# A change to a kernel

A Trainium2 kernel in raw Bass for eight cores. Each change is traced through the code before it is run; then its result is given, and at the end why.

## The inputs

From the reference program:

~~~python
kernel_name = 'mk_macaron_d2_jaxref_r8_dd94d2'
~~~

The reference program's inputs, by name, type and shape, before any split over the cores:

~~~text
L0_attn_x_bld: float32 [16, 512, 128]
L0_attn_Wq: float32 [128, 16, 64]
L0_attn_Wkv_down: float32 [128, 32]
L0_attn_Wk_up: float32 [32, 16, 64]
L0_attn_Wv_up: float32 [32, 16, 64]
L0_attn_Wout: float32 [16, 64, 128]
L0_ffn_gate_w: float32 [128, 8]
L0_ffn_gate_b: float32 [8]
L0_ffn_expert_w: float32 [8, 128, 128]
L0_ffn_expert_b: float32 [8, 128]
L1_attn_w_qkv: float32 [128, 3072]
L1_attn_w_out: float32 [1024, 128]
L1_attn_b_out: float32 [128]
L1_attn_w_th: float32 [16, 16]
L1_ffn_prototypes: float32 [32, 128]
L1_ffn_B: float32 [32, 16, 128]
L1_ffn_A: float32 [32, 128, 16]
L1_ffn_bias: float32 [32, 128]
L1_ffn_temp: float32 []
~~~

## The kernel

This version passes the check below. Parts that the changes do not touch are left out, as marked.

~~~python
import concourse.bass as bass
from concourse import mybir
from contextlib import ExitStack
F32 = mybir.dt.float32
BF16 = mybir.dt.bfloat16
F32R = mybir.dt.float32r
ALU = mybir.AluOpType
ACT = mybir.ActivationFunctionType
AX = mybir.AxisListType
P = 128
CORES = 8
NB, L, D = 16 // CORES, 512, 128
NT = L // P
H, HD = 16, 64
# ... lines 15 to 18 left out
LD = 32
NPROTO, RANK = 32, 16
NR = NPROTO * RANK
# ... lines 22 to 32 left out
def keep_warm(nc, m, bank, n):
    for _ in range(n):
        nc.tensor.matmul(bank[:, 0:P], m.ident[:, :], m.ident[:, :], start=True, stop=True)
class Signal:
    def __init__(self, nc, name, per=1):
        self.sem, self.per = nc.alloc_semaphore(name), per
    def at(self, use, k=None):
        return use * self.per + (self.per if k is None else k)
class Chain(Signal):
# ... lines 42 to 46 left out
class Side:
# ... lines 48 to 62 left out
class Norm:
# ... lines 64 to 80 left out
    def vector_sums(self, dve, u):
        nc = self.nc
        dve.wait_ge(self.bn_done.sem, self.bn_done.at(u))
        nc.vector.tensor_tensor(self.sums[:, 0, :], self.st[:, :, 1], self.st[:, :, 4], ALU.add)
        nc.vector.tensor_tensor(self.sums[:, 1, :], self.st[:, :, 1], self.st[:, :, 4], ALU.subtract)
        nc.vector.scalar_tensor_tensor(self.sums[:, 2, :], self.st[:, :, 2], EPS * D, self.st[:, :, 5],
                                       ALU.add, ALU.add).then_inc(self.sums_done.sem, 1)
# ... lines 88 to 93 left out
    def vector_var(self, dve, u):
        nc = self.nc
        dve.wait_ge(self.diff_done.sem, self.diff_done.at(u))
        nc.vector.scalar_tensor_tensor(self.var_eps[:, :], self.sums[:, 2, :], 1.0 / D, self.sums[:, 3, :],
                                       ALU.mult, ALU.add).then_inc(self.stats_done.sem, 1)
# ... lines 99 to 128 left out
class MoeHead:
    LOW_AT, HIGH_AT, LOW_OUT, HIGH_OUT, PAIR_AT, ADD_AT = (27, 41, 52, 56), (34, 40, 47, 54), (29, 46, 53, 57), (34, 40, 47, 56), (41, 43, 56, 57), (57, 57, 62, 62)
class Moe:
    TICKS = 65
    WARM = (1, 1, 5, 2)
    LOW_AT, HIGH_AT, LOW_OUT, HIGH_OUT, PAIR_AT, ADD_AT = (26, 44, 50, 59), (33, 41, 47, 55), (31, 46, 54, 61), (37, 44, 49, 55), (43, 51, 53, 59), (48, 53, 59, 64)
    def __init__(self, nc, sb, m):
# ... lines 136 to 141 left out
        self.wT = sb("moe_wT", [P, P])
# ... lines 143 to 149 left out
        self.wt_ps, self.wt_sb, self.bias_ps = s("weightsT"), s("weightsT_copied"), s("bias_product")
        self.y_low, self.y_high = s("low_experts", NT), s("high_experts", NT)
        self.parts, self.pairs, self.summed, self.done = s("parts", NT), s("pairs_summed", NT), s("parts_summed", NT), s("x_added", NT)
        self.gate = Chain(nc, "moe_gate_steps", 5)
        self.mix = Chain(nc, "moe_mix_steps", 4 * NT + 1)
    def on(self, use):
        return MoeHead if use == 0 else self
    def mixed(self, use, k):
        return self.mix.at(use, 4 * (k + 1) + (k > 0))
    def vector(self, dve):
        nc, m, norm = self.nc, self.m, self.norm
        lg, ex, small, w, gate, mix = self.lg, self.ex, self.small, self.w, self.gate, self.mix
        def add_low(use, b, k, e):
            if e == 0:
                dve.wait_ge(self.y_low.sem, self.y_low.at(use, k + 1))
            xk = m.x[:, b * NT + k, :]
            if mix.count:
                dve.wait_ge(mix.sem, mix.count)
            nc.vector.scalar_tensor_tensor(xk, m.side[0][:, e * D:(e + 1) * D], w[:, k, e:e + 1], xk,
                                           ALU.mult, ALU.add).then_inc(mix.sem, 1)
            mix.step()
        def tick(use, b, t):
            if t == 0:
# ... lines 173 to 175 left out
                else:
                    dve.wait_ge(self.done.sem, self.done.at(use - 1))
# ... lines 178 to 203 left out
            elif t == 25:
                dve.wait_ge(gate.sem, gate.step())
                nc.vector.tensor_reduce(small[:, 3, :], lg[:, :, :], AX.X, ALU.add).then_inc(gate.sem, 1)
# ... lines 207 to 214 left out
            for k in range(NT):
                if t == self.on(use).LOW_OUT[k]:
# ... lines 217 to 219 left out
                elif self.on(use).LOW_OUT[k] < t < self.on(use).LOW_OUT[k] + 4:
                    add_low(use, b, k, t - self.on(use).LOW_OUT[k])
            if t == 38:
# ... lines 223 to 225 left out
                nc.vector.tensor_tensor(xb, xb, m.side[0].rearrange("p (k o) -> p k o", o=D), ALU.add).then_inc(mix.sem, 1)
                mix.step()
        return tick
    def scalar(self, act):
# ... lines 230 to 241 left out
        def tick(use, b, t):
# ... lines 243 to 250 left out
            elif t == 31:
                act.wait_ge(self.wt_ps.sem, self.wt_ps.at(use))
                nc.scalar.copy(self.wT[:, :], m.side[1][:, 0:P]).then_inc(self.wt_sb.sem, 1)
            for k in range(NT):
                if t == self.on(use).HIGH_OUT[k]:
                    part_high(use, k, (4, 5))
                elif t == self.on(use).HIGH_OUT[k] + 1:
                    part_high(use, k, (6, 7))
        return tick
    def pool(self, pool):
        nc, m = self.nc, self.m
        def add_pairs(use, k):
            q = k % 2
            pool.wait_ge(self.parts.sem, self.parts.at(use, k + 1))
            nc.gpsimd.tensor_tensor(self.sum2[:, q], self.part[:, q, 0:2], self.part[:, q, 2:4], ALU.add).then_inc(self.pairs.sem, 1)
            pool.wait_ge(self.pairs.sem, self.pairs.at(use, k + 1))
            if k == 0 and use:
                pool.wait_ge(self.done.sem, self.done.at(use - 1))
            nc.gpsimd.tensor_tensor(self.total[:, k], self.sum2[:, q, 0], self.sum2[:, q, 1], ALU.add).then_inc(self.summed.sem, 1)
        def add_high(use, b, k):
            pool.wait_ge(self.mix.sem, self.mixed(use, k) + (k == 0))
            pool.wait_ge(self.summed.sem, self.summed.at(use, k + 1))
            xk = m.x[:, b * NT + k, :]
            nc.gpsimd.tensor_tensor(xk, xk, self.total[:, k], ALU.add).then_inc(self.done.sem, 1)
        def tick(use, b, t):
            if t == 5:
                self.norm.pool_rstd(pool, use)
            for k in range(NT):
                if t == self.on(use).PAIR_AT[k]:
                    add_pairs(use, k)
                if t == self.on(use).ADD_AT[k]:
                    add_high(use, b, k)
        return tick
    def tensor(self, pe):
        nc, m, norm = self.nc, self.m, self.norm
        def experts(k, half, signal):
            nc.tensor.matmul(m.side[half], self.xnT[:, k * P:(k + 1) * P], m.expert_w[:, half * L:(half + 1) * L],
                             start=True, stop=True).then_inc(signal.sem, 1)
        def tick(use, b, t):
            if t == 12:
                if use in m.side_free_for_moe:
                    pe.wait_ge(*m.side_free_for_moe[use])
                norm.tensor(pe, use, m.side[0])
            elif t == 16:
                pe.wait_ge(norm.out.sem, norm.out.at(use))
                if use == 0:
                    pe.wait_ge(*m.gate_loaded)
                nc.tensor.matmul(m.side[1][:, 0:NT * NE].rearrange("p (k e) -> p k e", e=NE), m.ident[:, :], bc(m.gate_b[:, :], 1, NT),
                                 start=True, stop=False, skip_group_check=True)
                for k in range(NT):
                    last = nc.tensor.matmul(m.side[1][:, k * NE:(k + 1) * NE], self.xnT[:, k * P:(k + 1) * P],
                                            m.gate_w[:, :], start=False, stop=(k == NT - 1), skip_group_check=True)
                last.then_inc(self.logits.sem, 1)
            elif t == 29:
                pe.wait_ge(self.w_done.sem, self.w_done.at(use))
                nc.tensor.transpose(m.side[1][:, 0:P], self.w[:, :, :].rearrange("p k e -> p (k e)"),
                                    m.ident[:, :]).then_inc(self.wt_ps.sem, 1)
            elif t == 36:
                pe.wait_ge(self.wt_sb.sem, self.wt_sb.at(use))
                pe.wait_ge(self.mix.sem, self.mixed(use, 0))
                if use == 0:
                    pe.wait_ge(m.expert_b_loaded, 16 * NT)
                nc.tensor.matmul(m.side[0], self.wT[:, :], m.expert_b[:, :, :].rearrange("p k o -> p (k o)"),
                                 start=True, stop=True).then_inc(self.bias_ps.sem, 1)
            for k in range(NT):
                if t == self.on(use).LOW_AT[k]:
                    if k:
                        pe.wait_ge(self.mix.sem, self.mixed(use, k - 1) + (k == 1))
                    else:
                        keep_warm(nc, m, m.side[0], self.WARM[use])
                        if use == 0:
                            pe.wait_ge(*m.first_loaded)
                    experts(k, 0, self.y_low)
                if t == self.on(use).HIGH_AT[k]:
                    if k:
                        pe.wait_ge(self.parts.sem, self.parts.at(use, k))
                    else:
# ... lines 328 to 333 stand in the diff
    WEIGH_AT, DOWN_AT, TURN_AT, BACK_AT, UP_AT = (42, 48, 52, 56), (36, 46, 48, 54), (47, 50, 55, 57), (45, 60, 62, 63), (56, 58, 61, 62)
    def __init__(self, nc, sb, m):
        self.nc, self.m = nc, m
        self.norm = Norm(nc, sb, m, "proto")
        t = lambda name: sb("proto_" + name, [P, NT, NPROTO])
        self.x2 = sb("proto_x2", [P, NT])
        self.d2, self.eq, self.rest, self.key = t("d2"), t("eq"), t("rest"), t("key")
        self.first, self.second, self.w = t("first"), t("second"), t("w")
        self.dist = sb("proto_dist", [P, 2, NT])
        self.small = sb("proto_small", [P, 10, NT])
        self.wT = sb("proto_wT", [P, P])
        self.hw = sb("proto_hw", [P, 2, NPROTO, RANK])
        self.hwT = sb("proto_hwT", [P, NR // P, L])
        self.squares_out = self.hwT[:, 0, :].rearrange("p (k d) -> p k d", d=D)
        self.xnT = sb("proto_xnT", [P, L])
        s = lambda name, per=1: Signal(nc, "proto_" + name, per)
        self.cross, self.sq, self.pair_done, self.dist_done = s("cross_products"), s("xn_squares"), s("two_smallest"), s("distances")
        self.gap, self.e_done, self.w_done = s("distance_gap"), s("second_exp"), s("weights")
# ... lines 352 to 363 stand in the diff
        nc, m, norm = self.nc, self.m, self.norm
        d2, eq, key, first, second, small, top = self.d2, self.eq, self.key, self.first, self.second, self.small, self.top
        def smallest(value, onehot, at, done, i):
            v, kmax = small[:, at, :], small[:, at + 1, :]
            dve.wait_ge(top.sem, top.step()) if i else None
            if i == 0:
                nc.vector.tensor_reduce(v, value, AX.X, ALU.min).then_inc(top.sem, 1)
            elif i == 1:
                nc.vector.tensor_tensor(eq[:, :, :], value, bc(v, 2, NPROTO), ALU.is_equal).then_inc(top.sem, 1)
            elif i == 2:
                nc.vector.tensor_tensor(key[:, :, :], eq[:, :, :], bc(m.rank_back[:, :], 1, NT), ALU.mult).then_inc(top.sem, 1)
            elif i == 3:
                nc.vector.tensor_reduce(kmax, key[:, :, :], AX.X, ALU.max).then_inc(top.sem, 1)
            else:
                nc.vector.tensor_tensor(onehot, key[:, :, :], bc(kmax, 2, NPROTO), ALU.is_equal).then_inc(done.sem, 1)
        def weigh(use, k):
            dve.wait_ge(self.h.sem, self.h.at(use, k + 1))
            if k >= 2:
                dve.wait_ge(self.ht.sem, self.ht.at(use, k - 1))
            nc.vector.tensor_tensor(self.hw[:, k % 2], self.down_bank(use, k).rearrange("p (n r) -> p n r", r=RANK),
                                    bc(self.w[:, k, :], 2, RANK), ALU.mult).then_inc(self.hw_done.sem, 1)
        def add(use, b):
            dve.wait_ge(self.o.sem, self.o.at(use))
            xb = m.x[:, b * NT:(b + 1) * NT, :]
            nc.vector.tensor_tensor(xb, xb, m.side[0].rearrange("p (k o) -> p k o", o=D), ALU.add).then_inc(self.done.sem, 1)
        def tick(use, b, t):
            if t == 0:
                if use and use != self.LAST:
                    dve.wait_ge(self.done.sem, self.done.at(use - 1))
                dve.wait_ge(*m.x_for_proto[use])
                norm.vector_partials(use, b, (NT - 1,) if use == self.LAST else (0, 1))
            elif t == 1:
                if use != self.LAST:
                    norm.vector_partials(use, b, (2, 3))
            elif t == 2:
                norm.vector_sums(dve, use)
            elif t == 3:
                norm.vector_mean(dve, use)
            elif t == 4:
                norm.vector_var(dve, use)
            elif t in (9, 10):
                norm.vector_apply(dve, use, b, ((0, 1), (2, 3))[t - 9])
                if t == 10 and use == self.LAST:
                    add(use - 1, b - 1)
            elif 20 <= t < 25:
                if t == 20:
                    dve.wait_ge(self.near.sem, self.near.at(use))
                    top.begin(use)
                smallest(d2[:, :, :], first[:, :, :], 0, top, t - 20)
            elif t == 25:
                dve.wait_ge(top.sem, top.step())
                nc.vector.scalar_tensor_tensor(self.rest[:, :, :], first[:, :, :], BIG, d2[:, :, :], ALU.mult, ALU.add).then_inc(top.sem, 1)
            elif 26 <= t < 31:
                if t == 26:
                    dve.wait_ge(top.sem, top.step())
                smallest(self.rest[:, :, :], second[:, :, :], 2, self.pair_done, t - 26)
            elif t == 34:
                dve.wait_ge(self.dist_done.sem, self.dist_done.at(use))
                nc.vector.tensor_tensor(small[:, 4, :], self.dist[:, 1, :], self.dist[:, 0, :], ALU.subtract).then_inc(self.gap.sem, 1)
            elif t == 37:
                dve.wait_ge(self.pair_done.sem, self.pair_done.at(use))
                dve.wait_ge(self.e_done.sem, self.e_done.at(use))
                nc.vector.tensor_scalar(small[:, 6, :], small[:, 5, :], 2.0, 2.0, ALU.mult, ALU.add).then_inc(top.sem, 1)
            elif t == 38:
                nc.vector.tensor_tensor(second[:, :, :], second[:, :, :], bc(small[:, 5, :], 2, NPROTO), ALU.mult).then_inc(top.sem, 1)
            elif t == 39:
                dve.wait_ge(top.sem, top.step())
                nc.vector.reciprocal(small[:, 7, :], small[:, 6, :]).then_inc(top.sem, 1)
            elif t == 40:
                dve.wait_ge(top.sem, top.step())
                nc.vector.tensor_tensor(first[:, :, :], first[:, :, :], second[:, :, :], ALU.add).then_inc(top.sem, 1)
                top.step()
# ... lines 436 to 447 stand in the diff
        def square(use, ks):
            for k in ks:
                last = nc.scalar.activation(self.squares_out[:, k, :], self.norm.xn[:, k, :], ACT.Square,
                                            accum_out=self.x2[:, k:k + 1])
            if k == NT - 1:
                last.then_inc(self.sq.sem, 1)
        def tick(use, b, t):
            if t in (11, 12) and use != self.LAST:
                act.wait_ge(self.norm.xn_done.sem, self.norm.xn_done.at(use))
                square(use, ((0, 1), (2, 3))[t - 11])
            elif t == 14:
                if use == self.LAST:
                    act.wait_ge(self.norm.xn_done.sem, self.norm.xn_done.at(use))
                    act.wait_ge(self.o.sem, self.o.at(use - 1))
                    square(use, (0,))
                self.norm.scalar(act, use, self.norm_bank(use), self.xnT[:, :])
                if use == self.LAST:
                    square(use, (1, 2, 3))
            elif t == 18:
                act.wait_ge(self.sq.sem, self.sq.at(use))
                act.wait_ge(self.cross.sem, self.cross.at(use))
                for k in range(NT):
                    last = nc.scalar.activation(self.d2[:, k, :], m.side[1][:, k * NPROTO:(k + 1) * NPROTO], ACT.Relu,
                                                bias=self.x2[:, k:k + 1], scale=-2.0)
                last.then_inc(self.near.sem, 1)
            elif t == 35:
                act.wait_ge(self.gap.sem, self.gap.at(use))
                nc.scalar.activation(self.small[:, 5, :], self.small[:, 4, :], ACT.Exp, scale=m.neg_inv_t[:, 0:1]).then_inc(self.e_done.sem, 1)
# ... lines 476 to 483 stand in the diff
        return tick
    def pool(self, pool):
        nc, m = self.nc, self.m
        def tick(use, b, t):
            if t == 5:
                self.norm.pool_rstd(pool, use)
            elif t == 22:
                pool.wait_ge(self.top.sem, self.top.at(use, 1))
                nc.gpsimd.tensor_tensor(self.dist[:, 0, :], self.small[:, 0, :], m.half[:, 0, :], ALU.pow)
            elif t == 29:
                pool.wait_ge(self.top.sem, self.top.at(use, 7))
                nc.gpsimd.tensor_tensor(self.dist[:, 1, :], self.small[:, 2, :], m.half[:, 1, :], ALU.pow).then_inc(self.dist_done.sem, 1)
        return tick
    def tensor(self, pe):
        nc, m, norm = self.nc, self.m, self.norm
        def down(use, k):
            if k and use != self.LAST:
                pe.wait_ge(self.hw_done.sem, self.hw_done.at(use, k))
            nc.tensor.matmul(self.down_bank(use, k), self.xnT[:, k * P:(k + 1) * P], m.BT[:, :, :].rearrange("p c r -> p (c r)"),
                             start=True, stop=True).then_inc(self.h.sem, 1)
        def turn(use, k):
            pe.wait_ge(self.hw_done.sem, self.hw_done.at(use, k + 1))
# ... lines 506 to 517 stand in the diff
                last = nc.tensor.matmul(m.side[0][:, k * D:(k + 1) * D], self.hwT[:, q, k * P:(k + 1) * P], m.AT[:, q, :],
                                        start=False, stop=(k == NT - 1 and q == NR // P - 1), skip_group_check=True)
            if k == NT - 1:
                last.then_inc(self.o.sem, 1)
        def tick(use, b, t):
            if t == 12:
                norm.tensor(pe, use, self.norm_bank(use))
            elif t == 16:
                pe.wait_ge(norm.out.sem, norm.out.at(use))
                nc.tensor.matmul(m.side[1][:, 0:P].rearrange("p (k n) -> p k n", n=NPROTO), m.ident[:, :], bc(m.proto_sq[:, :], 1, NT),
                                 start=True, stop=False, skip_group_check=True)
                for k in range(NT):
                    last = nc.tensor.matmul(m.side[1][:, k * NPROTO:(k + 1) * NPROTO], self.xnT[:, k * P:(k + 1) * P],
# ... lines 531 to 555 stand in the diff
    WARM_FIRST, WARM = 9, (5, 3, 4, 0, 0, 6, 8, 0, 3, 0, 2)
    ACT_AT = (18, 27, 28, 28, 31, 36, 36, 49, 57, 58, 65)
    def __init__(self, nc, m, a, latent, weights):
        self.nc, self.m, self.a, self.weights = nc, m, a, weights
        sem = lambda name: nc.alloc_semaphore("prep_" + name)
        self.cleared, self.filled, self.ident_ready = sem("cleared"), sem("filled"), sem("ident_ready")
        self.causal_ready, self.rows_cleared = sem("masks_causal"), sem("masks_cleared")
        self.window_steps, self.masks_ready = sem("window_steps"), sem("masks_ready")
        self.made, self.copied = sem("made"), sem("copied")
        self.first_loaded, self.latent_loaded, self.proto_loaded = sem("first_weights_loaded"), sem("latent_weights_loaded"), sem("proto_weights_loaded")
        p = latent.p[:, :, :, :].rearrange("p u j k -> p (u j k)")
        pT = latent.pT[:, :, :, :].rearrange("p u k q -> p (u k q)")
        at = 0
        def carve(flat, rows, n):
            nonlocal at
            at += n
            return flat[0:rows, at - n:at]
        self.wq0 = carve(p, P, NC * P).rearrange("p (c n) -> p c n", c=NC)
        self.wku = carve(p, LD, NC * P).rearrange("p (c n) -> p c n", c=NC)
        self.wvu = carve(p, LD, NC * P).rearrange("p (c n) -> p c n", c=NC)
        self.wo0 = carve(p, P, NC * D).rearrange("p (c n) -> p c n", c=NC)
        self.T0q = carve(p, P, NC * P).rearrange("p (c n) -> p c n", c=NC)
        self.T0k = carve(p, P, NC * LD).rearrange("p (c n) -> p c n", c=NC)
        self.T0v = carve(p, P, NC * LD).rearrange("p (c n) -> p c n", c=NC)
        self.Bn = carve(p, P, NR).rearrange("p (c n) -> p c n", n=P)
        at = 0
        self.An = carve(pT, P, NR)
        self.protos = carve(pT, NPROTO, P)
        self.causal = carve(pT, P, P)
        self.window = carve(pT, P, 2 * HG * KW).rearrange("p (a h k) -> p a h k", a=2, h=HG)
        self.back = carve(pT, P, NPROTO).bitcast(mybir.dt.int32)
        self.gate_loaded = nc.alloc_semaphore("prep_gate_weights_loaded")
        self.gate_loads = [
            (m.gate_w[:, :], a["gate_w"]),
            (m.gate_b[:, :], a["gate_b"].partition_broadcast(P)),
        ]
        self.first_loads = [
            (m.expert_w[:, :].rearrange("d (e o) -> d e o", o=D), a["expert_w"].rearrange("e d o -> d e o")),
        ]
        self.latent_loads = [
            (self.wq0.rearrange("p c n -> p (c n)"), a["Wq0"].rearrange("d h k -> d (h k)")),
            (self.wku.rearrange("p c n -> p (c n)"), a["Wk_up"].rearrange("d h k -> d (h k)")),
            (self.wvu.rearrange("p c n -> p (c n)"), a["Wv_up"].rearrange("d h k -> d (h k)")),
            (self.wo0, a["Wout0"].rearrange("h k o -> (h k) o").rearrange("(c p) o -> p c o", p=P)),
            (m.Wdown[:, :].rearrange("d (r c) -> d r c", c=LD), bc(a["Wkv_down"], 1, HG)),
        ]
        self.proto_loads = [
            (self.protos, a["prototypes"]),
            (self.Bn, a["Bf"].rearrange("n r i -> (n r) i").rearrange("(c p) i -> p c i", p=P)),
            (self.An.rearrange("o (n r) -> o n r", r=RANK), a["Af"].rearrange("n o r -> o n r")),
# ... lines 606 to 611 left out
        self.proto_transposes = [(m.protoT[:, :], [self.protos], self.all_proto),
                                 (m.BT[:, :, :], [self.Bn[:, c, :] for c in range(NR // P)], self.all_proto),
                                 (m.AT[:, :, :], [self.An[:, c * P:(c + 1) * P] for c in range(NR // P)], self.all_proto)]
# ... lines 615 to 618 left out
    def bank(self, n):
        return self.m.main[n % len(self.m.main)]
    def sync(self, sp):
        m, a = self.m, self.a
        x_view = lambda b: a["x_in"][b].rearrange("(k p) d -> p k d", p=P)
        sp.dma_start(m.x[:, 0:NT, :], x_view(0)).then_inc(m.x_loaded[0], 16)
        for dst, src in self.gate_loads:
            sp.dma_start(dst, src).then_inc(self.gate_loaded, 16)
        for dst, src in self.first_loads:
            sp.dma_start(dst, src).then_inc(self.first_loaded, 16)
        for dst, src in self.latent_loads:
            sp.dma_start(dst, src).then_inc(self.latent_loaded, 16)
        sp.wait_ge(self.cleared, 2)
        for k in range(NT):
            sp.dma_start(m.expert_b[32 * k:32 * k + NE, k, :], a["expert_b"]).then_inc(m.expert_b_loaded, 16)
        for b in range(1, NB):
            sp.dma_start(m.x[:, b * NT:(b + 1) * NT, :], x_view(b)).then_inc(m.x_loaded[b], 16)
        for dst, src in self.proto_loads:
            sp.dma_start(dst, src).then_inc(self.proto_loaded, 16)
        for dst, src in self.weights.loads(a):
            sp.dma_start(dst, src).then_inc(self.weights.loaded.sem, 16)
        for k in range(NT):
            sp.dma_start(m.proto_b[32 * k:32 * k + NPROTO, k, :], a["bias1"]).then_inc(m.proto_b_loaded, 16)
    def pool(self, pool, side):
# ... lines 643 to 646 left out
        nc.gpsimd.memset(m.proto_b[:, :, :], 0.0).then_inc(self.cleared, 1)
# ... lines 648 to 681 left out
    def scalar(self, act, side):
        nc, m = self.nc, self.m
        def copy_transposes(n, group):
            dst, srcs, _ = group
            act.wait_ge(self.made, n + 1)
            rows = sum(x.shape[0] for x in srcs)
            src = self.bank(n)[:, 0:rows]
# ... lines 689 to 695 left out
        def copy_outputs(n, s):
            act.wait_ge(self.made, n + 1)
            for j in (s, s + 2):
                rows = slice(j * LD, (j + 1) * LD)
                last = nc.scalar.copy(m.Wvo0[rows, :, :], self.bank(n)[rows, :].rearrange("p (g o) -> p g o", o=D))
# ... lines 701 to 714 left out
    def tensor(self, pe, side):
        nc, m = self.nc, self.m
        def free(n):
            if n >= len(m.main):
                pe.wait_ge(self.copied, n - len(m.main) + 1)
            return self.bank(n)
        def transpose(n, group):
            _, srcs, loaded = group
            bank, rows = free(n), srcs[0].shape[0]
            keep_warm(nc, m, bank, self.WARM[n])
            pe.wait_ge(*loaded)
            for j, src in enumerate(srcs):
                last = nc.tensor.transpose(bank[:, j * rows:(j + 1) * rows], src, m.ident[0:rows, 0:rows])
            last.then_inc(self.made, 1)
        def queries(n, s):
            k, bank = slice(s * HD, (s + 1) * HD), free(n)
            keep_warm(nc, m, bank, self.WARM[n])
# ... lines 732 to 735 left out
        def outputs(n, s):
            k, bank = slice(s * HD, (s + 1) * HD), free(n)
            keep_warm(nc, m, bank, self.WARM[n])
# ... lines 739 to 745 left out
        keep_warm(nc, m, self.bank(0), self.WARM_FIRST)
# ... lines 747 to 760 left out
class Weights:
# ... lines 762 to 782 left out
    def needs(self, n):
        kind, w, q = self.GROUPS[n]
        if kind == "VO":
            return 1 + self.GROUPS.index(("T", 0, q))
        return 1 + self.GROUPS.index(("T", 0, 4)) if kind == "first" else 0
# ... lines 788 to 840 left out
class Fold:
# ... lines 842 to 853 left out
    def vector(self, dve):
        nc, m = self.nc, self.m
        def tick(use, b, t):
            x, y = m.temp[:, 0:1], m.temp[:, 1:2]
            if t == 0:
                dve.wait_ge(*m.weights_loaded)
                dve.wait_ge(*m.prepared)
                nc.vector.tensor_reduce(m.row_mask[:, :], m.ident[:, :].rearrange("p (g l) -> p l g", l=DL),
                                        AX.X, ALU.add).then_inc(self.mask_done.sem, 1)
# ... lines 863 to 880 left out
    def tensor(self, pe):
        nc, m = self.nc, self.m
        def mix(n):
# ... lines 884 to 888 left out
            nc.tensor.matmul(m.side[(n + 1) % 2], m.kron[:, :, :].rearrange("p h l -> p (h l)"),
                             m.rows[:, n * L:(n + 1) * L], start=True, stop=True).then_inc(self.products.sem, 1)
        def tick(use, b, t):
# ... lines 892 to 895 left out
            elif t in self.MIX_AT:
                mix(self.MIX_AT.index(t))
        return tick
    def scalar(self, act):
        nc, m = self.nc, self.m
        def tick(use, b, t):
# ... lines 902 to 904 left out
            elif t == self.IN_AT:
                act.wait_ge(self.rows_out.sem, 16)
                act.dma_start(m.rows[:, :], self.per_g.rearrange("g (l e) o -> (g l) (e o)", l=DL)).then_inc(self.rows_in.sem, 16)
# ... lines 908 to 910 left out
            elif t - 1 in self.MIX_AT:
                n = self.MIX_AT.index(t - 1)
# ... lines 913 to 923 left out
class Latent:
    NU = NT * NG
    UNITS = NB * NU
# ... lines 927 to 935 left out
    WARM = (3, 7)
# ... lines 937 to 970 left out
    def allocate(self, sb):
        self.norm = Norm(self.nc, sb, self.m, "latent")
        self.xnT = sb("latent_xnT", [P, NB, L])
# ... lines 974 to 976 left out
        self.latS = sb("latent_stack", [P, NB, L], F32R)
        self.lat = sb("lat", [P, NB, NT, LD])
# ... lines 979 to 984 left out
        self.psS, self.psJ = self.m.main[0:self.SBANKS], self.m.main[self.SBANKS:6]
# ... lines 986 to 988 left out
        before = sum(1 + (v % NT >= 2) for v in range(u))
# ... lines 990 to 1012 left out
    def made(self, n):
        return self.FIRST.index(n) + 1 if n in self.FIRST else n + 1
# ... lines 1015 to 1027 left out
    def bank(self, job):
        return self.psJ[self.jobs.index(job) % len(self.psJ)]
# ... lines 1030 to 1033 left out
    def freed(self, job):
        kind, b, n = job
        if kind == "turn":
            dve = self.by_dve(job)
            return self.back[dve].sem, self.copies(dve, self.turn_jobs.index(job) + 1)
# ... lines 1039 to 1045 left out
    def vector(self, dve, side):
# ... lines 1047 to 1071 left out
        def copy_back(jobs):
            for job in jobs:
                if self.by_dve(job):
                    _, u, k = job
                    dve.wait_ge(self.turned.sem, self.turn_jobs.index(job) + 1)
                    nc.vector.tensor_copy(self.pT[:, u % 2, k, :], self.bank(job)).then_inc(self.back[True].sem, 1)
        def add(outs):
            for job in outs:
# ... lines 1080 to 1082 left out
                nc.vector.tensor_tensor(xq, xq, self.bank(job)[:, 0:D], ALU.add).then_inc(self.added.sem, 1)
        dve.wait_ge(m.moe.done.sem, m.moe.done.at(0))
# ... lines 1085 to 1094 left out
        for s in range(self.STEPS):
            m.side_steps(side, s)
            for slot in range(self.SLOTS):
# ... lines 1098 to 1100 left out
                if slot == self.DVE_ADD:
                    add(self.outs(s - 5))
# ... lines 1103 to 1111 left out
                if (s, slot) == self.NORM_STATS:
                    dve.wait_ge(m.moe.done.sem, m.moe.done.at(1))
# ... lines 1114 to 1118 left out
    def scalar(self, act, side):
# ... lines 1120 to 1138 left out
        def copy_back(jobs):
            for job in jobs:
                if not self.by_dve(job):
                    _, u, k = job
                    act.wait_ge(self.turned.sem, self.turn_jobs.index(job) + 1)
# ... lines 1144 to 1200 left out
    def sync(self, sp):
        for group in range(1, NB * NG):
            b, g = divmod(group, NG)
            i = group % 2
            if group >= 2:
                sp.wait_ge(self.scores.sem, self.packs_through((group - 1) * NT - 1, HG))
            sp.wait_ge(self.high.sem, self.high.at(b, self.raised(g + 2)))
            for r in range(self.COPIES):
                if r == 2:
                    sp.wait_ge(self.low.sem, self.low.at(b, self.made(g + 2)))
                for j in range(HG):
                    sp.dma_start(self.qS[r * LD:(r + 1) * LD, i, j, :].bitcast(F32),
                                 (self.qh if r < 2 else self.ql)[j * LD:(j + 1) * LD, i, :].bitcast(F32)).then_inc(self.stacked.sem, 16)
    def tensor(self, pe, side):
# ... lines 1215 to 1222 left out
        def turn_norm(b):
            bank = take(("norm", b, 0))
            keep_warm(nc, m, bank, self.WARM[b])
# ... lines 1226 to 1238 left out
        def score(u, beat):
# ... lines 1240 to 1250 left out
            for j in range(j0, j1):
                nc.tensor.matmul(bank[:, j - j0, :], self.qS[:, (b * NG + g) % 2, j, qb * P:(qb + 1) * P], self.latS[:, b, 0:(qb + 1) * P],
                                 start=True, stop=False, skip_group_check=True)
                last = nc.tensor.matmul(bank[:, j - j0, qb * P:(qb + 1) * P], m.identb[:, :], m.causal[:, :], start=False, stop=True,
                                        skip_group_check=True)
# ... lines 1256 to 1314 left out
class Local:
    WB = P // QW
    KEYS = 2 * QW
    UNITS = NB * NW
# ... lines 1319 to 1326 left out
    WARM = (0, 0)
# ... lines 1328 to 1361 left out
    def allocate(self, sb):
        self.norm = Norm(self.nc, sb, self.m, "local")
        self.xnT = sb("local_xnT", [P, NB, QW + L])
        self.kwin = sb("kwin", [P, NB, NW, self.KEYS])
        self.xwin = sb("xwin", [P, NB, self.NPAIR, D])
        self.qk = sb("local_qk", [P, NB, NC, 2, QW + L])
# ... lines 1368 to 1370 left out
        self.x_first = sb("local_x_first", [P, NB, P])
        self.x_const = sb("local_x_const", [P, NB, 1 + P])
# ... lines 1373 to 1376 left out
        self.psS, self.psJ = self.m.main[0:2], self.m.main[2:6]
# ... lines 1378 to 1400 left out
    def bank(self, job):
        return self.psJ[self.jobs.index(job) % len(self.psJ)]
# ... lines 1403 to 1420 left out
        bank = self.bank(("proj", b, n))
# ... lines 1422 to 1446 left out
    def pool(self, pool, side):
# ... lines 1448 to 1454 left out
        def add_bias(b):
            pool.wait_ge(self.norm.xn_done.sem, self.norm.xn_done.at(b))
            xb = m.x[:, b * NT:(b + 1) * NT, :]
            nc.gpsimd.tensor_tensor(xb, xb, bc(m.b_out[:, :], 1, NT), ALU.add).then_inc(self.biased.sem, 1)
# ... lines 1459 to 1475 left out
    def vector(self, dve, side):
# ... lines 1477 to 1502 left out
        def add(outs):
            for job in outs:
# ... lines 1505 to 1508 left out
                xk = m.x[:, b * NT + k, :]
                nc.vector.tensor_tensor(xk, xk, self.bank(job)[:, 0:D], ALU.add).then_inc(self.added.sem, 1)
                if b == NB - 1 and k:
                    dve.wait_ge(self.added.sem, self.added.at(b, k))
                    m.proto.norm.vector_partials(m.proto.LAST, b, (k - 1,))
        def sum_M(half):
            at = slice(half * D // 2, (half + 1) * D // 2)
            nc.vector.tensor_reduce(self.M_sum[:, at], m.M1[:, :, at].rearrange("p h o -> p o h"), AX.X, ALU.add).then_inc(self.summed.sem, 1)
        dve.wait_ge(m.proto.done.sem, m.proto.done.at(0))
# ... lines 1518 to 1532 left out
        for s in range(self.STEPS):
            self.side_steps(side, s)
            for slot in range(self.SLOTS):
# ... lines 1536 to 1546 left out
                if slot == self.DVE_ADD:
                    add(self.outs(s - 2))
                if (s, slot) == self.NORM_STATS:
                    dve.wait_ge(m.proto.done.sem, m.proto.done.at(1))
# ... lines 1551 to 1618 left out
    def tensor(self, pe, side):
# ... lines 1620 to 1627 left out
        def turn_norm(b):
            bank = take(("norm", b, 0))
            keep_warm(nc, m, bank, self.WARM[b])
# ... lines 1631 to 1651 left out
        def score(v):
# ... lines 1653 to 1659 left out
            for i in range(2):
                if v:
                    pe.wait_ge(self.exp.sem, self.exp.at(2 * (v - 1) + i))
                nc.tensor.matmul(self.psS[i][:, 0:NG * KW], m.identb[:, :], m.window[:, min(w + i, 1), i:i + NG * KW],
                                 start=True, stop=False, skip_group_check=True)
            for g in range(NG):
                for i in range(2):
                    at = w + i
                    for j in range(HG):
                        c, s = divmod(g * HG + (j ^ i), 2)
                        rows = slice(s * HD, (s + 1) * HD)
                        last = nc.tensor.matmul(self.psS[i][j * QW:(j + 1) * QW, g * KW + 1 - i:(g + 1) * KW - i],
                                                self.qk[rows, b, c, 0, (at + 1) * QW:(at + 2) * QW], self.qk[rows, b, c, 1, at * QW:at * QW + self.KEYS],
                                                start=False, stop=(g == NG - 1), skip_group_check=True)
# ... lines 1674 to 1743 left out
def program(nc, x_in, Wq0, Wkv_down, Wk_up, Wv_up, Wout0, gate_w, gate_b, expert_w, expert_b,
            w_qkv, w_out, b_out, w_th, prototypes, Bf, Af, bias1, temp, out):
    inputs = locals()
    stored = nc.alloc_semaphore("stored")
    ctx = ExitStack()
    with ctx:
        class m:
            pass
        def allocator(stack):
            return lambda name, shape, dt=F32: stack.enter_context(nc.sbuf_tensor(name, shape, dt))
        sb = allocator(ctx)
        m.x = sb("x_res", [P, NB * NT, D])
# ... lines 1756 to 1765 left out
        m.proto_b = sb("proto_b", [P, NT, D])
        m.temp = sb("temp", [P, 2])
        m.neg_inv_t = sb("neg_inv_t", [P, 1])
        m.BT = sb("BT", [P, NR // P, P])
        m.AT = sb("AT", [P, NR // P, D])
# ... lines 1771 to 1777 left out
        m.main, m.side = banks[0:6], banks[6:8]
        m.x_loaded = [nc.alloc_semaphore(f"x{b}_loaded") for b in range(NB)]
        m.expert_b_loaded, m.proto_b_loaded = nc.alloc_semaphore("expert_biases_loaded"), nc.alloc_semaphore("proto_biases_loaded")
        m.moe, m.proto = moe, proto = Moe(nc, sb, m), Proto(nc, sb, m)
        latent, local = Latent(nc, m), Local(nc, m)
        m.x_for_moe = [(m.x_loaded[0], 16), (m.x_loaded[1], 16), (latent.added.sem, latent.added.at(0)), (latent.added.sem, latent.added.at(1))]
        m.x_for_proto = [(moe.done.sem, moe.done.at(2)), (moe.done.sem, moe.done.at(3)),
# ... lines 1785 to 1787 left out
        with ExitStack() as stack:
# ... lines 1789 to 1800 left out
            m.rows = lsb("rows_per_h", [P, H * D])
# ... lines 1802 to 1804 left out
            m.side_free_for_weights = (moe.done.sem, moe.done.at(1))
# ... lines 1806 to 1811 left out
            beside_latent1 = ticks("moe", moe, 2, 0) + ticks("proto", proto, 0, 0)
            beside_local0 = ticks("moe", moe, 3, 1) + ticks("proto", proto, 1, 1)
            m.after_local = [ticks("proto", proto, 2 + b, b) for b in range(NB)]
            def side_steps(side, s):
                if s == latent.FIRST_STEPS:
                    side.finish()
                    side.start(beside_latent01, latent.SIDE[1])
                if s == latent.SWITCH:
                    side.finish()
                    side.start(beside_latent1, latent.SIDE[2])
            m.side_steps = side_steps
            def side_of(engine, eng):
                programs = {"vector": lambda x: x.vector(eng), "scalar": lambda x: x.scalar(eng),
                            "pool": lambda x: x.pool(eng), "tensor": lambda x: x.tensor(eng)}[engine]
                return Side({"moe": programs(moe), "proto": programs(proto), "weights": programs(weights), "fold": programs(fold)})
            def start_latent(side):
                side.start(beside_latent0, latent.SIDE[0])
            with nc.Block() as block:
                @block.sync
                def _(sp):
                    prepare.sync(sp)
                    latent.sync(sp)
                @block.gpsimd
                def _(pool):
                    side = side_of("pool", pool)
                    side.start(m.first_side, len(m.first_side))
                    prepare.pool(pool, side)
                    start_latent(side)
                    latent.pool(pool, side)
                @block.vector
                def _(dve):
                    side = side_of("vector", dve)
                    side.start(m.first_side, len(m.first_side))
                    prepare.vector(dve, side)
                    start_latent(side)
                    latent.vector(dve, side)
                @block.scalar
                def _(act):
                    side = side_of("scalar", act)
                    side.start(m.first_side, len(m.first_side))
                    prepare.scalar(act, side)
                    start_latent(side)
                    latent.scalar(act, side)
                @block.tensor
                def _(pe):
                    side = side_of("tensor", pe)
                    side.start(m.first_side, len(m.first_side))
                    prepare.tensor(pe, side)
                    start_latent(side)
                    latent.tensor(pe, side)
        nc.all_engine_barrier()
        with ExitStack() as stack:
            local.allocate(allocator(stack))
# ... lines 1865 to 1874 stand in the diff
                    side.start(beside_local0, local.SIDE[0])
                    local.pool(pool, side)
                @block.vector
                def _(dve):
                    side = side_of("vector", dve)
                    side.start(beside_local0, local.SIDE[0])
                    local.vector(dve, side)
                @block.scalar
                def _(act):
                    side = side_of("scalar", act)
                    side.start(beside_local0, local.SIDE[0])
                    local.scalar(act, side)
                @block.tensor
                def _(pe):
                    side = side_of("tensor", pe)
                    side.start(beside_local0, local.SIDE[0])
                    local.tensor(pe, side)
_INS = ['L0_attn_x_bld', 'L0_attn_Wq', 'L0_attn_Wkv_down', 'L0_attn_Wk_up', 'L0_attn_Wv_up', 'L0_attn_Wout',
        'L0_ffn_gate_w', 'L0_ffn_gate_b', 'L0_ffn_expert_w', 'L0_ffn_expert_b', 'L1_attn_w_qkv', 'L1_attn_w_out',
        'L1_attn_b_out', 'L1_attn_w_th', 'L1_ffn_prototypes', 'L1_ffn_B', 'L1_ffn_A', 'L1_ffn_bias', 'L1_ffn_temp']
def kernel(**inputs):
    import numpy as _np
    from concourse.bass_utils import run_bass_kernel_spmd as _run
    nc = bass.Bass("TRN2", target_bir_lowering=False)
    shared, args = {}, []
    for name in _INS:
        a = _np.ascontiguousarray(inputs[name])
        if name == 'L1_ffn_temp':
            a = a.reshape(1)
        shape = a.shape
        if name == 'L0_attn_x_bld':
            x = a
            shape = (NB,) + a.shape[1:]
        else:
            shared[f"in_{name}"] = a
        args.append(nc.dram_tensor(f"in_{name}", shape, mybir.dt.from_np(a.dtype), kind="ExternalInput").ap())
    out = nc.dram_tensor("out", (NB, L, D), F32, kind="ExternalOutput").ap()
    program(nc, *args, out)
    maps = [dict(shared, in_L0_attn_x_bld=_np.ascontiguousarray(x[c * NB:(c + 1) * NB])) for c in range(CORES)]
    r = _run(nc, maps, core_ids=list(range(CORES)))
    return _np.concatenate([r.results[c]["out"] for c in range(CORES)], axis=0)
~~~

## The check

Each version is built for the chip and then run in the instruction-level simulator with its race detector on. The run must end, and the outputs must be finite and agree with the reference within bounds. A version can fail by a data race, a semaphore race, a deadlock, NaN or inf, wrong values, a read of memory that it has not written, or a refusal by the build. The simulator fills memory that was never written with NaN and refuses most reads of bytes that still belong to an earlier tile. The race detector takes semaphore waits and drains, with what follows from them, as order. Queue order serves between TensorE's matmuls and transposes, except in the row-tile case below; on another engine it does not order a compute instruction's write after an earlier compute instruction's read, whatever the distance. It also counts as data races, when nothing orders them, two engines on one PSUM bank and 32-partition quadrant, reads included; two matmuls from different row tiles of one tiling mode into one bank and quadrant; and two Pool instructions in which different Q7 cores both read or both write the same 16 partitions, the cores being counted from each operand's start partition. A wait on an engine's compute instruction covers its earlier compute instructions. Most reads of SBUF or PSUM bytes last written under another tensor's name are refused, padding included.

## Change 1, to the kernel above

~~~diff
--- before.py
+++ after.py
@@ -328,6 +328,9 @@
                         pe.wait_ge(self.wt_sb.sem, self.wt_sb.at(use))
                     experts(k, 1, self.y_high)
         return tick
+class ProtoLast:
+    WEIGH_AT, DOWN_AT, TURN_AT, BACK_AT, UP_AT = (44, 45, 46, 47), (36, 36, 36, 36), (45, 46, 48, 50), (45, 46, 47, 48), (47, 49, 51, 52)
+    WARM = 14
 class Proto:
     TICKS = 64
     LAST = 2 * NB - 1
@@ -352,12 +355,17 @@
         self.wt_ps, self.wt_sb = s("weightsT"), s("weightsT_copied")
         self.h, self.hw_done, self.ht, self.ht_sb = s("down", NT), s("down_weighted", NT), s("downT", NT), s("downT_copied", NT)
         self.o, self.done = s("up"), s("x_added")
+        self.last_o, self.last_done = s("last_up", NT), s("last_x_added", NT)
         self.near = s("distances_squared")
         self.top = Chain(nc, "proto_nearest_steps", 14)
     def down_bank(self, use, k):
         return self.m.main[k] if use == self.LAST else self.m.side[0]
+    def on(self, use):
+        return ProtoLast if use == self.LAST else self
     def norm_bank(self, use):
         return self.m.main[0] if use == self.LAST else self.m.side[0]
+    def last_up_bank(self, k):
+        return (self.m.side[0] if k % 2 == 0 else self.m.main[k])[:, k * D:(k + 1) * D]
     def turn_bank(self, use, k):
         return self.m.main[NT + k % 2] if use == self.LAST else self.m.side[1]
     def vector(self, dve):
@@ -436,12 +444,17 @@
             elif t == 41:
                 dve.wait_ge(top.sem, top.step())
                 nc.vector.tensor_tensor(self.w[:, :, :], first[:, :, :], bc(small[:, 7, :], 2, NPROTO), ALU.mult).then_inc(self.w_done.sem, 1)
-            elif t in self.WEIGH_AT:
-                if t == self.WEIGH_AT[0]:
+            elif t in self.on(use).WEIGH_AT:
+                if t == self.on(use).WEIGH_AT[0]:
                     dve.wait_ge(self.w_done.sem, self.w_done.at(use))
-                weigh(use, self.WEIGH_AT.index(t))
-            elif t == 63 and use != self.LAST - 1:
+                weigh(use, self.on(use).WEIGH_AT.index(t))
+            elif t == 63 and use < self.LAST - 1:
                 add(use, b)
+            elif t == 63 and use == self.LAST:
+                for k in range(NT):
+                    dve.wait_ge(self.last_o.sem, k + 1)
+                    xk = m.x[:, b * NT + k, :]
+                    nc.vector.tensor_tensor(xk, xk, self.last_up_bank(k), ALU.add).then_inc(self.last_done.sem, 1)
         return tick
     def scalar(self, act):
         nc, m = self.nc, self.m
@@ -476,8 +489,8 @@
             elif t == 44:
                 act.wait_ge(self.wt_ps.sem, self.wt_ps.at(use))
                 nc.scalar.copy(self.wT[:, :], m.side[1][:, 0:P]).then_inc(self.wt_sb.sem, 1)
-            elif t in self.BACK_AT:
-                k = self.BACK_AT.index(t)
+            elif t in self.on(use).BACK_AT:
+                k = self.on(use).BACK_AT.index(t)
                 act.wait_ge(self.ht.sem, self.ht.at(use, k + 1))
                 nc.scalar.copy(self.hwT[:, :, k * P:(k + 1) * P],
                                self.turn_bank(use, k).rearrange("p (c t) -> p c t", t=P)).then_inc(self.ht_sb.sem, 1)
@@ -506,12 +519,22 @@
             free = k - 1 if use == self.LAST else k
             if free > 0:
                 pe.wait_ge(self.ht_sb.sem, self.ht_sb.at(use, free))
-            elif k == 0:
+            elif k == 0 and use != self.LAST:
                 pe.wait_ge(self.wt_sb.sem, self.wt_sb.at(use))
             flat = self.hw[:, k % 2].rearrange("p n r -> p (n r)")
             for q in range(NR // P):
                 last = nc.tensor.transpose(self.turn_bank(use, k)[:, q * P:(q + 1) * P], flat[:, q * P:(q + 1) * P], m.ident[:, :])
             last.then_inc(self.ht.sem, 1)
+        def last_up(k):
+            if k == 0:
+                pe.wait_ge(self.wt_sb.sem, self.wt_sb.at(self.LAST))
+                pe.wait_ge(self.hw_done.sem, self.hw_done.at(self.LAST, NT))
+            nc.tensor.matmul(self.last_up_bank(k), self.wT[:, :], m.proto_b[:, k, :], start=True, stop=False, skip_group_check=True)
+            pe.wait_ge(self.ht_sb.sem, self.ht_sb.at(self.LAST, k + 1))
+            for q in range(NR // P):
+                last = nc.tensor.matmul(self.last_up_bank(k), self.hwT[:, q, k * P:(k + 1) * P], m.AT[:, q, :],
+                                        start=False, stop=(q == NR // P - 1), skip_group_check=True)
+            last.then_inc(self.last_o.sem, 1)
         def up(use, k):
             pe.wait_ge(self.ht_sb.sem, self.ht_sb.at(use, k + 1))
             for q in range(NR // P):
@@ -531,25 +554,26 @@
                                             m.protoT[:, :], start=False, stop=(k == NT - 1), skip_group_check=True)
                 last.then_inc(self.cross.sem, 1)
             elif t == 43:
+                if use == self.LAST:
+                    pe.wait_ge(self.done.sem, self.done.at(use - 1))
+                    keep_warm(nc, m, m.side[0], ProtoLast.WARM)
                 pe.wait_ge(self.w_done.sem, self.w_done.at(use))
                 nc.tensor.transpose(m.side[1][:, 0:P], self.w[:, :, :].rearrange("p k n -> p (k n)"),
                                     m.ident[:, :]).then_inc(self.wt_ps.sem, 1)
             for k in range(NT):
-                if t == self.TURN_AT[k]:
+                if t == self.on(use).TURN_AT[k]:
                     turn(use, k)
-                if t == (self.DOWN_AT[0] if use == self.LAST else self.DOWN_AT[k]):
+                if t == (self.on(use).DOWN_AT[0] if use == self.LAST else self.on(use).DOWN_AT[k]):
                     down(use, k)
-            if t == self.UP_AT[0]:
+            if t == self.on(use).UP_AT[0] and use != self.LAST:
                 pe.wait_ge(self.hw_done.sem, self.hw_done.at(use))
-                if use == self.LAST:
-                    pe.wait_ge(self.done.sem, self.done.at(use - 1))
                 if use == 0:
                     pe.wait_ge(m.proto_b_loaded, 16 * NT)
                 nc.tensor.matmul(m.side[0], self.wT[:, :], m.proto_b[:, :, :].rearrange("p k o -> p (k o)"),
                                  start=True, stop=False, skip_group_check=True)
             for k in range(NT):
-                if t == self.UP_AT[k]:
-                    up(use, k)
+                if t == self.on(use).UP_AT[k]:
+                    last_up(k) if use == self.LAST else up(use, k)
         return tick
 class Prepare:
     PE_AT = (17, 19, 21, 21, 30, 32, 33, 39, 42, 53, 61)
@@ -1865,10 +1889,13 @@
             with nc.Block() as block:
                 @block.sync
                 def _(sp):
-                    for b in range(NB):
-                        sp.wait_ge(proto.done.sem, proto.done.at(2 + b))
-                        sp.dma_start(out[b].rearrange("(k p) d -> p k d", p=P), m.x[:, b * NT:(b + 1) * NT, :]).then_inc(stored, 16)
-                    sp.wait_ge(stored, 16 * NB)
+                    rows = [out[b].rearrange("(k p) d -> p k d", p=P) for b in range(NB)]
+                    sp.wait_ge(proto.done.sem, proto.done.at(2))
+                    sp.dma_start(rows[0], m.x[:, 0:NT, :]).then_inc(stored, 16)
+                    for k in (0, 2):
+                        sp.wait_ge(proto.last_done.sem, k + 2)
+                        sp.dma_start(rows[1][:, k:k + 2, :], m.x[:, NT + k:NT + k + 2, :]).then_inc(stored, 16)
+                    sp.wait_ge(stored, 16 * 3)
                 @block.gpsimd
                 def _(pool):
                     side = side_of("pool", pool)
~~~

### Trace

1. The diff, hunk by hunk.
 - Hunk 1 adds `ProtoLast`, a tick schedule for use `LAST`, plus `WARM = 14`.
 - Hunk 2 adds Signals `last_o` and `last_done`, the selector `on`, and `last_up_bank(k)`: side[0] for k = 0 and 2, main[1] and main[3] for k = 1 and 3, at columns k*128.
 - Hunk 3 (DVE) moves `weigh` to 44..47 for the last use and replaces its `add` at t = 63 by four per-k adds, which increment `last_done`.
 - Hunk 4 (ACT) moves the copies into `hwT` to 45..48.
 - Hunk 5 (PE) drops turn(0)'s `wt_sb` wait for the last use and adds `last_up`.
 - Hunk 6 (PE) moves the wait on `done.at(use - 1)` to t = 43, adds 14 warm matmuls into side[0], and routes the up step to `last_up`.
 - Hunk 7 (SP) stores batch 1 in two halves, gated by `last_done`, and waits for `stored` at 48.

2. Use numbers. NB = 2, so `LAST` = 3 and NT = 4. `done.at(use - 1)` with use 3 is done.at(2) = 3. Use 2 skips its t = 63 add (2 < 2 is false), and the DVE runs it as `add(use - 1, b - 1)` at t = 10 of use 3. Uses 0 and 1 add at t = 63. The increments total 3, so the PE wait at t = 43 is met. SP's `done.at(2)` is also 3.

3. Do the warm matmuls at t = 43 disturb side[0]? The last reader is that t = 10 add, and `pe.wait_ge(self.done.sem, self.done.at(use - 1))` stands right before them. norm_bank(3) is main[0] and down_bank(3, k) is main[k], so no other last-use step up to t = 43 keeps data in side[0]. The earlier `up` of use 2 is on the same PE queue. Closed by that wait.

4. PE order for use 3: down 0..3 at 36, transpose of w at 43, turn(0) at 45, turn(1) at 46, last_up(0) at 47, turn(2) at 48, last_up(1) at 49, turn(3) at 50, last_up(2) at 51, last_up(3) at 52. DVE: weigh 0..3 at 44..47, then the adds at 63. ACT: wT copy at 44, hwT copies at 45..48.

5. Does this order deadlock? weigh(0) needs h(1), given by down at 36. weigh(2) needs ht(3, 1), from turn(0), which needs hw_done of weigh(0). weigh(3) needs turn(1), which needs weigh(1). last_up(0) at 47 waits `hw_done.at(LAST, NT)`: the four weighs need only turn(0) and turn(1), both ahead of it in the PE queue. turn(2) needs ht_sb for free = 1 and turn(3) for free = 2; ACT copies need ht of their own k. last_up(1) needs ht_sb 2, last_up(2) needs ht_sb 3, from turn(2) at 48, and last_up(3) needs ht_sb 4, from turn(3) at 50. No cycle.

6. Removed wait in turn(0). It writes main[4]. hw_done(3, 1), which it awaits, follows the DVE's whole earlier queue, and through `e_done` it follows ACT's work up to its t = 35. Earlier readers on either engine are covered as long as their ticks precede it. The `wt_sb` wait itself reappears in last_up(0), ahead of the read of wT.

7. hwT and wT. ACT's wT write waits wt_ps, issued after use 2's up matmuls on PE. The copy into hwT waits ht(3, k+1), likewise later than those reads. `hwT` slices k*128 are disjoint per k. proto_b was waited for at use 0. Nothing is unwritten here.

8. main[1] and main[3] as up banks. Their prior readers are weigh(1) and weigh(3). last_up(0) waits for all four hw_done, so the writes at 49 and 52 come after those reads. ACT reads main[4] and main[5] at that point, which are other banks.

9. side[0] holds both k = 0 and k = 2. Data first: last_up(2) begins with `start=True`, which clears the bank's has_written bits and not its data. Group 0 has already had its last matmul, so its columns 0:128 keep their values. Values are correct if accesses do not overlap in time.

10. Is the DVE read of group 0 ordered with the PE write of group 2? The DVE at t = 63 runs `dve.wait_ge(self.last_o.sem, k + 1)`; for k = 0 the value is 1, reached when last_up(0) completes. It then reads side[0][:, 0:128]. After last_up(0), PE waits only on `ht_sb` (and hw_done, in turn). Before last_up(2), writing side[0][:, 256:384], the wait is ht_sb(3, 3). That comes from ACT's copy at 47, which waits ht of turn(2), which waits hw_done(3) and ht_sb(1). The DVE increments on this path come from weighs at 44..47, all before the t = 63 adds.

11. Does anything on PE or ACT wait for `last_done`? The printed waits are SP's alone, with values 2 and 4. In the other direction, add 0 waits for last_o 1, not 3. So add 0 and last_up(2) have no order either way, and they share one bank on all four quadrants. Disjoint columns do not help: the Trainium skill's PSUM page makes the bank × quadrant the unit of collision for two engines and says a semaphore must guard it.

12. Remaining pairs. add 1 reads main[1], which PE does not write again. add 2 waits last_o 3, after PE's last write to side[0]. add 3 reads main[3] after last_o 4. Only the k = 0 add clashes.

13. Stores. `last_done` reaches 2 after k = 0, 1 and 4 after k = 2, 3; the first store reads m.x rows NT..NT+1, disjoint from the later adds. `stored` receives 3 × 16 = 48, as awaited. Operands of the adds are one PSUM and one SBUF input, both [128, 128], which is legal.

14. Weighing. Deadlock, shapes, values and initial contents close. The unordered pair of step 10 holds on every schedule in the ordering relation, since no semaphore path joins the DVE read of side[0] for k = 0 to PE's matmuls of k = 2. The forecast is a data race reported on PSUM bank side[0].

Verdict before the run: it fails with a data race (chance of passing: 4 in 100).

### Result

The version failed with a data race.

~~~text
PsumBankConflict: PSUM bank conflict (core 0): DVE READ(bank6) and the earlier PE WRITE(bank6) both use PSUM bank 6, partitions 0-31, and nothing orders them: the earlier instruction is PE instruction #2269 and engine DVE is only synchronized with PE instructions through #2255.
Prior Instruction I-6025 :  PE Matmult out=[dt.float32@bank6_set+256:[[512, 128], [1, 128]]] in=[dt.float32@proto_b_set+256:[[512, 128], [1, 128]], dt.float32@proto_wT_set:[[128, 128], [1, 128]]] start_tensor_calc=True stop_tensor_calc=False tile_size=(128, 128) tile_position=(0, 0) 
Current Instruction I-4273 : DVE TensorTensor out=[dt.float32@x_res_set+512:[[1024, 128], [1, 128]]] in=[dt.float32@x_res_set+512:[[1024, 128], [1, 128]], dt.float32@bank6_set:[[512, 128], [1, 128]]] op=AluOpType.add  update:S[proto_last_x_added]++1
~~~

## Trying a fix

Steps 10 and 11 found it: #2269 is `last_up(2)`'s bias matmul into bank6, `side[0]`; I-4273 is the k = 0 add, synchronized only through #2255, the end of `last_up(0)`. `last_up_bank` sets it off. Group 2 needs another free bank, which `main[2]` provides without another wait.

~~~diff
--- before.py
+++ after.py
@@ -366,5 +366,5 @@
         return self.m.main[0] if use == self.LAST else self.m.side[0]
     def last_up_bank(self, k):
-        return (self.m.side[0] if k % 2 == 0 else self.m.main[k])[:, k * D:(k + 1) * D]
+        return (self.m.side[0] if k == 0 else self.m.main[k])[:, k * D:(k + 1) * D]
     def turn_bank(self, use, k):
         return self.m.main[NT + k % 2] if use == self.LAST else self.m.side[1]
~~~

Each up group now has its own bank, so no add shares one with a later matmul. The new risk is `main[2]`: its last reader is `weigh(2)`, and `last_up(0)` waits for all four `hw_done` counts before `last_up(2)` writes. The turns use `main[4]` and `main[5]`. No semaphore total or allocation changes. A fault in left-out code that the first report hid remains possible, but the printed waits and store counts close. Chance of passing: 92 in 100.

The patched version passed the check.

The run confirms that giving k = 2 `main[2]` clears the conflict and that no fault remained behind it for the check; the patched version was not run on a chip. The patch cures the fault. It adds no wait and keeps the per-tile adds and split stores. Having last_up(2) wait for `last_done` at 1 would also order the pair, but would hold PE for the add.

## Why change 1 failed

The deciding rule is in the check's text and on the Trainium skill's PSUM page: two engines on one bank × quadrant need order, even at disjoint columns. Before the change all four k also shared one bank, but `add` waited for `o`, which only k = NT - 1 increments. That page says an actual overlap raises `PSUM_COLLISION` and that colliding readers mostly get wrong data, so a chip would be harmed when the two coincide (not run).

The trace in hindsight. The forecast was right, and by the true cause: steps 10 and 11 decided it. Step 10 has one false statement: "Before last_up(2), writing side[0][:, 256:384], the wait is ht_sb(3, 3)". The bias matmul is issued before `pe.wait_ge(self.ht_sb.sem, ...)` in `last_up`. The latest waits ahead of it in the queue are turn(3)'s hw_done for k = 3 and ht_sb for free = 2, so within `last_up(2)` ht_sb for 3 gates only the four matmuls after the bias matmul. The finding stands, and the message names exactly that ungated bias matmul. Step 6 rested on left-out lines for the earlier readers of main[4]. The patched version keeps turn(0) as the change left it and passed, which settles that doubt for the checker. The trace named no second fault, and the run showed none.

To carry over. When one completion signal is split into per-tile signals so that a reader starts early, check that no later tile's matmul writes the bank and quadrants being read unless a wait orders it after the read: disjoint columns of one PSUM bank do not separate PE from DVE.
